# A change to a kernel

A Trainium2 kernel in Tile. Each change is traced through the code before it is run; then its result is given, and at the end why.

## The kernel

This version passes the check below.

~~~python
from contextlib import ExitStack
import heapq
import concourse.bass as bass
import concourse.tile as tile
from concourse import mybir
from concourse.masks import make_identity
from concourse._compat import with_exitstack
F32 = mybir.dt.float32
BF16 = mybir.dt.bfloat16
I32 = mybir.dt.int32
AF = mybir.ActivationFunctionType
ALU = mybir.AluOpType
AX = mybir.AxisListType
PSUM = bass.MemoryType.PSUM
P = 128
FAR = -(2.0**100)
LOWEST = -3.0e38
EPS = 1e-5
PE, DVE, ACT, POOL, SP = range(5)
LAG = {PE: 230, DVE: 140, ACT: 150, POOL: 100, SP: 4000}
SLOTS = {"b8": (8, 3), "b4": (11, 4), "b2": (12, 4), "b1": (10, 2), "ps": (8, 2), "tiny": (1000, 0)}
DEPTH = 3
PERIOD = 110000
class Later:
    def __init__(self, kind, name, shape, dtype=F32):
        self.kind, self.name, self.shape, self.dtype = kind, name, shape, dtype
        self.real = None
        self.log = []
        self.left = 0
        self.owner = None
    def __getitem__(self, index):
        index = index if isinstance(index, tuple) else (index,)
        box = []
        for k, n in enumerate(self.shape):
            i = index[k] if k < len(index) else slice(None)
            box.append((i, i + 1) if isinstance(i, int) else i.indices(n)[:2])
        return Ref(self, index, tuple(box))
    @property
    def all(self):
        return self[()]
class Ref:
    def __init__(self, of, index, box, views=()):
        self.of, self.index, self.box, self.views = of, index, box, views
    def view(self, f):
        return Ref(self.of, self.index, self.box, self.views + (f,))
    def ap(self):
        a = self.of.real[self.index] if self.index else self.of.real
        for f in self.views:
            a = f(a)
        return a
class Piece:
    __slots__ = ("engine", "ns", "run", "after", "then", "waits", "ready", "tiles", "key", "graph", "start", "tail", "args")
class Plan:
    def __init__(self):
        self.graphs = []
    def begin(self):
        self.pieces = []
        self.graphs.append(self.pieces)
    def add(self, engine, ns, outs, ins, run, holds=()):
        p = Piece()
        p.engine, p.ns, p.run, p.graph = engine, ns, run, len(self.graphs) - 1
        p.then, p.tiles, p.waits, p.ready, p.tail = [], [], 0, 0, 0
        p.args = [*outs, *ins]
        p.after = {}
        for refs, writes in ((ins, False), (outs, True)):
            for r in refs:
                if not isinstance(r, Ref):
                    continue
                t = r.of
                if t.kind == "":
                    continue
                if t.owner is None:
                    t.owner = p
                elif t.owner is not p:
                    p.after[id(t.owner)] = t.owner
                for box, q, wrote in t.log:
                    if (writes or wrote) and q is not p and all(a < d and c < b for (a, b), (c, d) in zip(box, r.box)):
                        p.after[id(q)] = q
                if writes:
                    t.log = [
                        e for e in t.log if not all(c <= a and b <= d for (a, b), (c, d) in zip(e[0], r.box))
                    ]
                t.log.append((r.box, p, writes))
                if t not in p.tiles:
                    p.tiles.append(t)
                    t.left += 1
        for t in holds:
            t.owner = p
            t.left += 1
            p.tiles.append(t)
        for q in p.after.values():
            q.then.append(p)
        self.pieces.append(p)
    def order(self):
        for b, pieces in enumerate(self.graphs):
            for p in reversed(pieces):
                p.tail = p.ns + max(
                    (q.tail + (LAG[p.engine] if q.engine != p.engine else 0) for q in p.then), default=0
                )
            for n, p in enumerate(pieces):
                p.waits = len(p.after)
                p.key = (b * PERIOD - p.tail, b, n)
        free = {k: n for k, (n, _) in SLOTS.items()}
        held = [dict.fromkeys(SLOTS, 0) for _ in self.graphs]
        undone = [len(g) for g in self.graphs]
        ready = [[] for _ in LAG]
        idle = [True] * len(LAG)
        events, n, oldest, admitted, done = [], 0, 0, 0, []
        def admit():
            nonlocal admitted
            while admitted < len(self.graphs) and admitted < oldest + DEPTH:
                for p in self.graphs[admitted]:
                    if p.waits == 0:
                        heapq.heappush(ready[p.engine], (p.key, p))
                admitted += 1
        def may(p):
            need = {}
            for t in p.tiles:
                if t.owner is p:
                    need[t.kind] = need.get(t.kind, 0) + 1
            for k, c in need.items():
                rest = free[k] - c
                if rest < 0:
                    return None
                if p.graph != oldest and rest < SLOTS[k][1] - held[oldest][k]:
                    return None
            return need
        admit()
        now = 0
        while True:
            for e in range(len(LAG)):
                if not idle[e]:
                    continue
                back = []
                while ready[e]:
                    key, p = heapq.heappop(ready[e])
                    need = may(p)
                    if need is None:
                        back.append((key, p))
                        continue
                    for k, c in need.items():
                        free[k] -= c
                        held[p.graph][k] += c
                    p.start = now
                    done.append(p)
                    idle[e] = False
                    n += 1
                    heapq.heappush(events, (now + p.ns, 0, n, e, None))
                    heapq.heappush(events, (now + p.ns + LAG[e], 1, n, e, p))
                    for q in p.then:
                        if q.engine == e:
                            n += 1
                            heapq.heappush(events, (now + p.ns, 2, n, e, q))
                    break
                for x in back:
                    heapq.heappush(ready[e], x)
            if not events:
                break
            now = events[0][0]
            while events and events[0][0] == now:
                _, kind, _, e, p = heapq.heappop(events)
                if kind == 0:
                    idle[e] = True
                    continue
                arrived = [p] if kind == 2 else [q for q in p.then if q.engine != e]
                for q in arrived:
                    q.waits -= 1
                    if q.waits == 0 and q.graph < admitted:
                        heapq.heappush(ready[q.engine], (q.key, q))
                if kind == 1:
                    for t in p.tiles:
                        t.left -= 1
                        if t.left == 0:
                            free[t.kind] += 1
                            held[p.graph][t.kind] -= 1
                    undone[p.graph] -= 1
                    while oldest < len(self.graphs) and undone[oldest] == 0:
                        oldest += 1
                        admit()
        if oldest < len(self.graphs):
            left = [p for p in self.graphs[oldest] if p not in done]
            raise RuntimeError(f"the plan is stuck: {free} {held[oldest]} {[[(t.name, t.kind) for t in p.tiles] + [p.waits] for p in left[:6]]}")
        self.end = now
        return done
@with_exitstack
def gat_stack(
    ctx: ExitStack,
    tc: tile.TileContext,
    x: bass.AP,
    adj: bass.AP,
    w0: bass.AP,
    a0: bass.AP,
    mlp1_w: bass.AP,
    mlp1_b: bass.AP,
    mlp2_w: bass.AP,
    mlp2_b: bass.AP,
    w_fc: bass.AP,
    a_fc: bass.AP,
    w_hand: bass.AP,
    a_hand: bass.AP,
    w2: bass.AP,
    a2: bass.AP,
    w3: bass.AP,
    a3: bass.AP,
    out: bass.AP,
):
    nc = tc.nc
    B, N, D = x.shape
    NT = N // P
    KD = D // P
    H = a0.shape[0]
    HD = D // H
    F = mlp1_w.shape[1]
    KF = F // P
    HF = F // 2
    const = ctx.enter_context(tc.tile_pool(name="const", bufs=1))
    sb = ctx.enter_context(tc.tile_pool(name="sb", bufs=1))
    small = ctx.enter_context(tc.tile_pool(name="small", bufs=8))
    ps = ctx.enter_context(tc.tile_pool(name="ps", bufs=SLOTS["ps"][0], space=PSUM))
    def sized(kind, name, shape, dtype=F32):
        return sb.tile(shape, dtype, name=name, tag=kind, bufs=SLOTS[kind][0])
    def take(t):
        if t.kind == "ps":
            t.real = ps.tile(t.shape, t.dtype, name=t.name, tag="ps")
        elif t.kind == "tiny":
            t.real = small.tile(t.shape, t.dtype, name=t.name)
        else:
            t.real = sized(t.kind, t.name, t.shape, t.dtype)
    ident = const.tile([P, P], F32, name="ident")
    make_identity(nc, ident)
    ones = const.tile([P, 2], F32, name="ones")
    nc.gpsimd.memset(ones, 1.0)
    minus1 = const.tile([P, 1], F32, name="minus1")
    nc.gpsimd.memset(minus1, -1.0)
    neg_half = const.tile([P, NT], F32, name="neg_half")
    nc.gpsimd.memset(neg_half, -0.5)
    def load_w(w, name, extra=0):
        k = w.shape[0] // P
        n = w.shape[1]
        t = const.tile([P, k, n + extra], F32, name=name)
        nc.sync.dma_start(out=t[:, :, :n], in_=w.rearrange("(k p) n -> p k n", p=P))
        return t
    def fold(dst, wt, n_heads, hd, a_row, which):
        for k in range(wt.shape[1]):
            prod = sized("b2", "prod", [P, n_heads, hd])
            nc.vector.tensor_tensor(
                prod,
                wt[:, k, : n_heads * hd].rearrange("p (h d) -> p h d", h=n_heads),
                a_row[:, :, which, :],
                ALU.mult,
            )
            nc.vector.tensor_reduce(dst[:, k, :], prod, AX.X, ALU.add)
    def bcast_row(a, n_heads, hd, name):
        t = sized("b4", "a_row_" + name, [P, n_heads, 2, hd])
        nc.scalar.dma_start(
            out=t.rearrange("p h s d -> p (h s d)"),
            in_=a.rearrange("x y -> (x y)").rearrange("(o n) -> o n", o=1).to_broadcast([P, n_heads * 2 * hd]),
        )
        return t
    w0x = load_w(w0, "w0x", 2 * H)
    ar = bcast_row(a0, H, HD, "0")
    fold(w0x[:, :, D : D + H], w0x, H, HD, ar, 0)
    fold(w0x[:, :, D + H : D + 2 * H], w0x, H, HD, ar, 1)
    adj_sb = sized("b8", "adj_sb", [P, NT, N], I32)
    nc.sync.dma_start(out=adj_sb, in_=adj.rearrange("(t p) j -> p t j", p=P))
    def transposed(m, name):
        mT = const.tile([P, NT, N], BF16, name="farT_" + name)
        for jt in range(NT):
            tr = ps.tile([P, N], F32, name="tr", tag="ps")
            for it in range(NT):
                nc.tensor.transpose(
                    tr[:, it * P : (it + 1) * P], m[:, it, jt * P : (jt + 1) * P], ident
                )
            nc.vector.tensor_copy(mT[:, jt, :], tr)
        return mT
    def masks(op, name):
        m = sized("b8", "m_" + name, [P, NT, N])
        nc.vector.tensor_scalar(m, adj_sb, 0.0, FAR, op, ALU.mult)
        some = const.tile([P, NT], F32, name="some_" + name)
        nc.vector.tensor_reduce(some, m, AX.X, ALU.max)
        lift = const.tile([P, NT], F32, name="lift_" + name)
        nc.vector.tensor_scalar(lift, some, -1.0, None, ALU.mult)
        nc.vector.tensor_scalar(some, some, 0.0, None, ALU.is_equal)
        mT = transposed(m, name)
        near = sized("b8", "near_" + name, [P, NT, N])
        far = const.tile([P, NT, N], BF16, name="far_" + name)
        for t in range(NT):
            nc.vector.tensor_scalar(near[:, t, :], m[:, t, :], some[:, t : t + 1], None, ALU.mult)
        nc.vector.tensor_copy(far, near)
        return m, mT, near, far, some, lift
    _, farT_nz, near, far_nz, some, lift_nz = masks(ALU.is_equal, "nz")
    farT_some = transposed(near, "some")
    m_pos, farT_pos, _, far_pos, _, lift_pos = masks(ALU.is_le, "pos")
    m_self = sized("b8", "m_self", [P, NT, N])
    nc.gpsimd.affine_select(
        out=m_self,
        in_=m_pos,
        pattern=[[P, NT], [-1, N]],
        compare_op=ALU.not_equal,
        fill=0.0,
        base=0,
        channel_multiplier=1,
    )
    farT_self = transposed(m_self, "self")
    w1 = load_w(mlp1_w, "w1")
    b1 = const.tile([P, KF], F32, name="b1")
    nc.scalar.dma_start(out=b1, in_=mlp1_b.rearrange("(k p) -> p k", p=P))
    wfc = const.tile([P, KF, 2, HF + 1], F32, name="wfc")
    for g in range(2):
        nc.sync.dma_start(
            out=wfc[:, :, g, :HF], in_=w_fc[:, g * HF : (g + 1) * HF].rearrange("(k p) n -> p k n", p=P)
        )
    ar = bcast_row(a_fc, 1, F, "fc")
    for s in range(2):
        for k in range(KF):
            prod = sized("b2", "prod", [P, 2, HF])
            nc.vector.tensor_tensor(
                prod,
                wfc[:, k, :, :HF],
                ar[:, 0, s, :].rearrange("p (g d) -> p g d", g=2),
                ALU.mult,
            )
            nc.vector.tensor_reduce(
                wfc[:, k, s, HF : HF + 1], prod.rearrange("p g d -> p (g d)"), AX.X, ALU.add
            )
    wm2 = load_w(mlp2_w, "wm2")
    b2 = const.tile([P, KD], F32, name="b2")
    nc.scalar.dma_start(out=b2, in_=mlp2_b.rearrange("(k p) -> p k", p=P))
    def load_gat(w, a, name):
        t = load_w(w, name, 2)
        ar = bcast_row(a, 1, D, name)
        fold(t[:, :, D : D + 1], t, 1, D, ar, 0)
        fold(t[:, :, D + 1 : D + 2], t, 1, D, ar, 1)
        return t
    whx = load_gat(w_hand, a_hand, "whx")
    w2x = load_gat(w2, a2, "w2x")
    w3x = load_gat(w3, a3, "w3x")
    plan = Plan()
    do = plan.add
    def dve(n):
        return 70 + 1.04 * n
    def act(n, pointers=0):
        return 45 + 0.9 * n + 80 * pointers
    def mm_ns(n):
        return 2 * max(110, 4 + 0.83 * n)
    def copy(engine, dst, src, n):
        if engine == ACT:
            do(ACT, act(n), [dst], [src], nc.scalar.copy)
        else:
            do(DVE, dve(n), [dst], [src], nc.vector.tensor_copy)
    def transposes(dst, srcs, holds=()):
        def run(o, *parts):
            return [nc.tensor.transpose(o[:, n * P : (n + 1) * P], a, ident) for n, a in enumerate(parts)]
        do(PE, 110 * len(srcs), [dst], srcs, run, holds)
    def product(dst, lhs, rhs, n, holds=()):
        nk = len(lhs)
        def run(o, *parts):
            return [
                nc.tensor.matmul(o, lhsT=parts[k], rhs=parts[nk + k], start=(k == 0), stop=(k == nk - 1))
                for k in range(nk)
            ]
        do(PE, nk * mm_ns(n), [dst], lhs + rhs, run, holds)
    def whole(t):
        r = Later("", "", t.shape)
        r.real = t
        return r
    W0, W1, WFC, WM2, WH, W2, W3 = (whole(t) for t in (w0x, w1, wfc, wm2, whx, w2x, w3x))
    def layernorm_relu_T(xt):
        stats = Later("tiny", "stats", [P, NT, 6])
        mv = Later("tiny", "mv", [P, NT, 2])
        rstd = Later("tiny", "rstd", [P, NT])
        shift = Later("tiny", "shift", [P, NT])
        h = Later("b4", "h", [P, NT, D])
        hT = Later("b4", "hT", [P, KD, N])
        for t in range(NT):
            do(DVE, 312, [stats[:, t, :]], [xt[:, t, :]], nc.vector.bn_stats)
        for t in range(NT):
            do(DVE, 90, [mv[:, t, :]], [stats[:, t, :]], nc.vector.bn_aggr)
        do(POOL, 200, [rstd.all], [mv[:, :, 1]], lambda o, a: nc.gpsimd.tensor_scalar(o, a, EPS, None, ALU.add))
        do(POOL, 1020, [rstd.all], [rstd.all], lambda o, a: nc.gpsimd.tensor_tensor(o, a, neg_half, ALU.pow))
        do(
            DVE,
            95,
            [shift.all],
            [mv[:, :, 0], rstd.all],
            lambda o, a, b: nc.vector.scalar_tensor_tensor(o, a, -1.0, b, ALU.mult, ALU.mult),
        )
        for t in range(NT):
            do(
                ACT,
                493,
                [h[:, t, :]],
                [xt[:, t, :], shift[:, t : t + 1], rstd[:, t : t + 1]],
                lambda o, a, m, s: nc.scalar.activation(o, a, AF.Relu, bias=m, scale=s),
            )
        for k in range(KD):
            tr = Later("ps", "tr", [P, N])
            transposes(tr.all, [h[:, t, k * P : (k + 1) * P] for t in range(NT)], () if k else [hT])
            copy(ACT if k % 2 == 0 else DVE, hT[:, k, :], tr.all, N)
        return hT
    def spread(cols, holds=()):
        row = Later("ps", "row", [P, N])
        transposes(row.all, [cols(t).view(lambda a: a.to_broadcast([P, P])) for t in range(NT)], holds)
        return row
    def peaks(t_col, far, peak):
        row = spread(t_col)
        for it in range(NT):
            left = Later("b1", "left", [P, N], BF16)
            def run(o, junk, a, it=it):
                return nc.vector.tensor_tensor_reduce(
                    out=junk,
                    in0=a,
                    in1=far[:, it, :],
                    scale=1.0,
                    scalar=LOWEST,
                    op0=ALU.add,
                    op1=ALU.max,
                    accum_out=o,
                )
            do(DVE, 700, [peak(it), left.all], [row.all], run)
    def score_columns(s, t, peak, lift, slope, shape):
        u, top, ca, cb, cc, ct = (Later("tiny", n, [P, *shape]) for n in ("u", "top", "ca", "cb", "cc", "ct"))
        stt = nc.vector.scalar_tensor_tensor
        do(DVE, 95, [u.all], [s, peak], lambda o, a, b: nc.vector.tensor_tensor(o, a, b, ALU.add))
        do(DVE, 95, [top.all], [u.all], lambda o, a: stt(o, a, slope, a, ALU.mult, ALU.max))
        if lift is not None:
            do(DVE, 95, [top.all], [top.all], lambda o, a: nc.vector.tensor_tensor(o, a, lift, ALU.subtract))
        do(DVE, 95, [ca.all], [s, top.all], lambda o, a, b: nc.vector.tensor_tensor(o, a, b, ALU.subtract))
        do(DVE, 95, [cb.all], [s, top.all], lambda o, a, b: stt(o, a, slope, b, ALU.mult, ALU.subtract))
        do(POOL, 200, [cc.all], [t], lambda o, a: nc.gpsimd.tensor_scalar(o, a, 1.0 - slope, None, ALU.mult))
        do(POOL, 200, [ct.all], [t], lambda o, a: nc.gpsimd.tensor_scalar(o, a, slope, None, ALU.mult))
        return ca, cb, cc, ct
    def weights_T(ca, cb, cc, ct, farT, even):
        rb = Later("b2", "rb", [P, N])
        pt = Later("b8", "pt", [P, NT, N])
        row_b = spread(cb, [rb, pt])
        copy(ACT, rb.all, row_b.all, N)
        row_a = spread(ca)
        for jt in range(NT):
            y = Later("b2", "y", [P, N])
            do(
                DVE,
                655,
                [y.all],
                [row_a.all, cc(jt), rb.all],
                lambda o, a, c, b: nc.vector.scalar_tensor_tensor(o, a, c, b, ALU.add, ALU.max),
            )
            if even:
                g = Later("b2", "g", [P, N])
                def mask(o, g, c, y, jt=jt):
                    return [
                        nc.gpsimd.tensor_scalar(g, farT[:, jt, :], 1.0, c, ALU.mult, ALU.add),
                        nc.gpsimd.tensor_tensor(o, y, g, ALU.add),
                    ]
                do(POOL, 1880, [y.all, g.all], [ct(jt), y.all], mask)
                do(ACT, 536, [pt[:, jt, :]], [y.all], lambda o, a: nc.scalar.activation(o, a, AF.Exp))
            else:
                def mask(o, y, jt=jt):
                    return nc.gpsimd.tensor_tensor(o, y, farT[:, jt, :], ALU.add)
                do(POOL, 1224, [y.all], [y.all], mask)
                do(
                    ACT,
                    624,
                    [pt[:, jt, :]],
                    [y.all, ct(jt)],
                    lambda o, a, c: nc.scalar.activation(o, a, AF.Exp, bias=c),
                )
        return pt
    def project(srcT, wx, n, holds=()):
        nk = srcT.shape[1]
        for t in range(NT):
            mm = Later("ps", "mm", [P, n])
            product(
                mm.all,
                [srcT[:, k, t * P : (t + 1) * P] for k in range(nk)],
                [wx(k) for k in range(nk)],
                n,
                holds if t == 0 else (),
            )
            yield t, mm
    def gat(srcT, wx, far, farT, lift, slope, own, finish):
        v = Later("b4", "v", [P, NT, D + 3])
        do(POOL, 80, [v[:, :, 0:1]], [srcT.all], lambda o, _: nc.gpsimd.memset(o, 1.0))
        for t, mm in project(srcT, lambda k: wx[:, k, : D + 2], D + 2):
            copy(ACT if t % 2 == 0 else DVE, v[:, t, 1 : D + 3], mm.all, D + 2)
        peak = Later("tiny", "peak", [P, NT])
        peaks(lambda t: v[:, t, D + 2 : D + 3], far, lambda it: peak[:, it : it + 1])
        if own:
            do(DVE, 95, [peak.all], [peak.all], lambda o, a: nc.vector.tensor_tensor(o, a, lift, ALU.subtract))
            do(
                DVE,
                95,
                [peak.all],
                [peak.all, v[:, :, D + 2]],
                lambda o, a, b: nc.vector.tensor_tensor(o, a, b, ALU.max),
            )
        cols = score_columns(v[:, :, D + 1], v[:, :, D + 2], peak.all, None if own else lift, slope, [NT])
        pt = weights_T(*(lambda t, c=c: c[:, t : t + 1] for c in cols), farT, not own)
        for it in range(NT):
            mm = Later("ps", "mm", [P, D + 1])
            product(
                mm.all,
                [pt[:, jt, it * P : (it + 1) * P] for jt in range(NT)],
                [v[:, jt, : D + 1] for jt in range(NT)],
                D + 1,
            )
            rden = Later("tiny", "rden", [P, 1])
            do(DVE, 90, [rden.all], [mm[:, 0:1]], nc.vector.reciprocal)
            finish(it, mm[:, 1 : D + 1], rden.all)
    def gat_heads(srcT, wx, far, farT, slope, finish):
        v = Later("b4", "vh", [P, NT, H, HD + 1])
        st = Later("tiny", "st", [P, 2, H, NT])
        do(POOL, 80, [v[:, :, :, 0:1]], [srcT.all], lambda o, _: nc.gpsimd.memset(o, 1.0))
        for t, mm in project(srcT, lambda k: wx[:, k, : D + 2 * H], D + 2 * H):
            copy(ACT, v[:, t, :, 1 : HD + 1], mm[:, :D].view(lambda a: a.rearrange("p (h d) -> p h d", h=H)), D)
            do(
                DVE,
                95,
                [st[:, :, :, t]],
                [mm[:, D : D + 2 * H].view(lambda a: a.rearrange("p (s h) -> p s h", s=2))],
                nc.vector.tensor_copy,
            )
        z = Later("b4", "zh", [P, NT, H, HD])
        peak = Later("tiny", "peak_h", [P, H, NT])
        for hd in range(H):
            peaks(lambda t: st[:, 1, hd, t : t + 1], far, lambda it: peak[:, hd, it : it + 1])
        cols = score_columns(st[:, 0], st[:, 1], peak.all, None, slope, [H, NT])
        for hd in range(H):
            pt = weights_T(*(lambda t, c=c: c[:, hd, t : t + 1] for c in cols), farT, False)
            mm = Later("ps", "mmh", [P, NT, HD + 1])
            for it in range(NT):
                product(
                    mm[:, it, :],
                    [pt[:, jt, it * P : (it + 1) * P] for jt in range(NT)],
                    [v[:, jt, hd, :] for jt in range(NT)],
                    HD + 1,
                    () if hd or it else [z],
                )
            rden = Later("tiny", "rdenh", [P, NT, 1])
            do(DVE, 100, [rden.all], [mm[:, :, 0:1]], nc.vector.reciprocal)
            do(
                DVE,
                95,
                [rden[:, :, 0]],
                [rden[:, :, 0]],
                lambda o, a: nc.vector.tensor_tensor(o, a, some, ALU.mult),
            )
            do(
                DVE,
                335,
                [z[:, :, hd, :]],
                [mm[:, :, 1 : HD + 1], rden.all],
                lambda o, a, r: nc.vector.tensor_tensor(o, a, r.to_broadcast([P, NT, HD]), ALU.mult),
            )
        for it in range(NT):
            finish(it, z[:, it].view(lambda a: a.rearrange("p h d -> p (h d)")), 1.0)
    def full_gat_T(srcT):
        stt = nc.vector.scalar_tensor_tensor
        hfc = Later("b8", "hfc", [P, NT, 2, HF + 1])
        for g in range(2):
            for t, mm in project(srcT, lambda k: WFC[:, k, g, :], HF + 1, () if g else [hfc]):
                copy(ACT if t % 2 == 0 else DVE, hfc[:, t, g, :], mm.all, HF + 1)
        s, t = hfc[:, :, 0, HF], hfc[:, :, 1, HF]
        row = spread(lambda t: hfc[:, t, 1, HF : HF + 1])
        tmax = Later("tiny", "tmax", [P, 1])
        do(DVE, dve(N), [tmax.all], [row.all], lambda o, a: nc.vector.tensor_reduce(o, a, AX.X, ALU.max))
        c = Later("tiny", "c", [P, 4, NT])
        u = Later("tiny", "uf", [P, NT])
        top = Later("tiny", "topf", [P, NT])
        do(DVE, 95, [u.all], [s, tmax.all], lambda o, a, m: nc.vector.tensor_scalar(o, a, m, None, ALU.add))
        do(DVE, 95, [top.all], [u.all], lambda o, a: stt(o, a, 0.2, a, ALU.mult, ALU.max))
        do(DVE, 95, [c[:, 0, :]], [u.all, top.all], lambda o, a, b: nc.vector.tensor_tensor(o, a, b, ALU.subtract))
        do(DVE, 95, [c[:, 1, :]], [u.all, top.all], lambda o, a, b: stt(o, a, 0.2, b, ALU.mult, ALU.subtract))
        do(DVE, 95, [c[:, 2, :]], [t, tmax.all], lambda o, a, m: nc.vector.tensor_scalar(o, a, m, None, ALU.subtract))
        do(DVE, 95, [c[:, 3, :]], [c[:, 2, :]], lambda o, a: nc.vector.tensor_scalar(o, a, 0.2, None, ALU.mult))
        do(ACT, 120, [c.all], [c.all], lambda o, a: nc.scalar.activation(o, a, AF.Exp))
        pt = Later("b8", "ptf", [P, NT, N])
        r_row = spread(lambda t: c[:, 0, t : t + 1], [pt])
        q_row = spread(lambda t: c[:, 1, t : t + 1])
        for jt in range(NT):
            ra = Later("b2", "ra", [P, N])
            do(
                ACT,
                570,
                [ra.all],
                [r_row.all, c[:, 2, jt : jt + 1]],
                lambda o, a, k: nc.scalar.activation(o, a, AF.Copy, scale=k),
            )
            do(
                DVE,
                665,
                [pt[:, jt, :]],
                [q_row.all, c[:, 3, jt : jt + 1], ra.all],
                lambda o, a, k, b: stt(o, a, k, b, ALU.mult, ALU.max),
            )
        dn = Later("ps", "dn", [P, NT, 2])
        for it in range(NT):
            product(dn[:, it, :], [pt[:, jt, it * P : (it + 1) * P] for jt in range(NT)], [whole(ones).all] * NT, 2)
        rden = Later("tiny", "rdenf", [P, NT])
        do(DVE, 95, [rden.all], [dn[:, :, 0]], nc.vector.reciprocal)
        rd = Later("b2", "rd", [P, N])
        rd_row = spread(lambda t: rden[:, t : t + 1], [rd])
        copy(ACT, rd.all, rd_row.all, N)
        for f in range(KF):
            mm = Later("ps", "mm", [P, N])
            g, at = divmod(f * P, HF)
            product(
                mm.all, [hfc[:, jt, g, at : at + P] for jt in range(NT)], [pt[:, jt, :] for jt in range(NT)], N
            )
            z = Later("b2", "zf", [P, N])
            e = Later("b2", "ef", [P, N])
            o = srcT[:, f, :]
            do(DVE, 600, [z.all], [mm.all, rd.all], lambda o, a, b: nc.vector.tensor_tensor(o, a, b, ALU.mult))
            do(ACT, 536, [e.all], [z.all], lambda o, a: nc.scalar.activation(o, a, AF.Exp))
            do(DVE, 340, [e.all], [e.all], lambda o, a: nc.vector.tensor_scalar(o, a, 1.0, None, ALU.min))
            do(ACT, 624, [e.all], [e.all], lambda o, a: nc.scalar.activation(o, a, AF.Exp, bias=minus1))
            do(DVE, 602, [z.all], [z.all, o], lambda o, a, b: stt(o, a, 0.0, b, ALU.max, ALU.add))
            do(DVE, 602, [o], [e.all, z.all], lambda o, a, b: stt(o, a, -1.0, b, ALU.add, ALU.add))
    def dense_relu_T(srcT, w, b, name, kind):
        nk, nf = srcT.shape[1], w.shape[2] // P
        o = Later(kind, name, [P, nf, N])
        for f in range(nf):
            mm = Later("ps", "mm", [P, N])
            product(
                mm.all, [w[:, k, f * P : (f + 1) * P] for k in range(nk)], [srcT[:, k, :] for k in range(nk)], N, () if f else [o]
            )
            def run(o, a, f=f):
                return nc.scalar.activation(o, a, AF.Relu, bias=b[:, f : f + 1])
            do(ACT, 580, [o[:, f, :]], [mm.all], run)
        return o
    def exp_and_relu(z, scale):
        e, r = Later("b1", "ez", [P, D]), Later("b1", "rz", [P, D])
        ns = 360 if isinstance(scale, Ref) else 306
        for o, f in ((e, AF.Exp), (r, AF.Relu)):
            do(ACT, ns, [o.all], [z, scale], lambda o, a, s=scale, f=f: nc.scalar.activation(o, a, f, scale=s))
        return e.all, r.all
    def add_elu(xt):
        def finish(it, z, scale):
            stt = nc.vector.scalar_tensor_tensor
            e, r = exp_and_relu(z, scale)
            xi = xt[:, it, :]
            do(DVE, 335, [e], [e, xi], lambda o, a, b: stt(o, a, 1.0, b, ALU.min, ALU.add))
            do(DVE, 335, [xi], [r, e], lambda o, a, b: stt(o, a, -1.0, b, ALU.add, ALU.add))
        return finish
    def add_relu_elu_elu(xt, res):
        def finish(it, z, scale):
            stt = nc.vector.scalar_tensor_tensor
            e, r = exp_and_relu(z, scale)
            xi = xt[:, it, :]
            do(DVE, 233, [e], [e], lambda o, a: nc.vector.tensor_scalar(o, a, 1.0, None, ALU.min))
            do(ACT, 408, [e], [e], lambda o, a: nc.scalar.activation(o, a, AF.Exp, bias=minus1))
            do(POOL, 707, [r], [r, res[:, it, :]], lambda o, a, b: nc.gpsimd.tensor_tensor(o, a, b, ALU.add))
            do(DVE, 343, [e], [e, r], lambda o, a, b: stt(o, a, -1.0, b, ALU.add, ALU.add))
            do(DVE, 343, [xi], [e, xi], lambda o, a, b: stt(o, a, 0.0, b, ALU.max, ALU.add))
        return finish
    def add_relu(xt):
        def finish(it, z, scale):
            r = Later("b1", "rz", [P, D])
            xi = xt[:, it, :]
            do(ACT, 360, [r.all], [z, scale], lambda o, a, s: nc.scalar.activation(o, a, AF.Relu, scale=s))
            do(POOL, 707, [xi], [xi, r.all], lambda o, a, b: nc.gpsimd.tensor_tensor(o, a, b, ALU.add))
        return finish
    for b in range(B):
        plan.begin()
        xt = Later("b4", "xt", [P, NT, D])
        def load(o, b=b):
            return nc.sync.dma_start(out=o, in_=x[b].rearrange("(t p) f -> p t f", p=P))
        def store(a, b=b):
            return nc.sync.dma_start(out=out[b].rearrange("(t p) f -> p t f", p=P), in_=a)
        do(SP, 100, [xt.all], [], load)
        hT = layernorm_relu_T(xt)
        gat_heads(hT, W0, far_nz, farT_some, 0.2, add_elu(xt))
        hT = layernorm_relu_T(xt)
        o1 = dense_relu_T(hT, W1, b1, "out1T", "b8")
        full_gat_T(o1)
        o3 = dense_relu_T(o1, WM2, b2, "out3T", "b4")
        res = Later("b4", "res", [P, NT, D])
        for t in range(0, NT, 2):
            tr = Later("ps", "tr", [P, 2 * D])
            transposes(
                tr.all, [o3[:, k, (t + i) * P : (t + i + 1) * P] for i in range(2) for k in range(KD)], () if t else [res]
            )
            copy(ACT, res[:, t : t + 2, :], tr.all.view(lambda a: a.rearrange("p (i f) -> p i f", i=2)), 2 * D)
        gat(o3, WH, far_pos, farT_pos, lift_pos, 0.2, False, add_relu_elu_elu(xt, res))
        hT = layernorm_relu_T(xt)
        gat(hT, W2, far_pos, farT_self, lift_pos, 0.2, True, add_elu(xt))
        hT = layernorm_relu_T(xt)
        gat(hT, W3, far_nz, farT_nz, lift_nz, 0.01, False, add_relu(xt))
        do(SP, 100, [], [xt.all], store)
    last = {}
    for p in plan.order():
        for t in p.tiles:
            if t.owner is p and t.real is None:
                take(t)
        made = p.run(*(r.ap() if isinstance(r, Ref) else r for r in p.args))
        for i in made if isinstance(made, list) else [made]:
            if p.engine in last:
                tc.add_manual_dep(
                    i.ins,
                    last[p.engine].ins.name,
                    mybir.DependencyInfo(mybir.DependencyClass.NoSync, mybir.DependencyReason.DATA),
                    reason="the plan",
                )
            last[p.engine] = i
_INS = [
    "x",
    "adj",
    "L0_gnn_W",
    "L0_gnn_a",
    "L1_gnn_mlp1_w",
    "L1_gnn_mlp1_b",
    "L1_gnn_mlp2_w",
    "L1_gnn_mlp2_b",
    "L1_gnn_W_fc",
    "L1_gnn_a_fc",
    "L1_gnn_W_hand",
    "L1_gnn_a_hand",
    "L2_gnn_W",
    "L2_gnn_a",
    "L3_gnn_W",
    "L3_gnn_a",
]
def kernel(**inputs):
    import numpy as _np
    import concourse.bacc as _bacc
    import concourse.tile as _tile
    from concourse import mybir as _mybir
    from concourse.bass_utils import run_bass_kernel_spmd as _run
    nc = _bacc.Bacc("TRN2", target_bir_lowering=False, num_devices=1)
    arrays, args = {}, []
    for name in _INS:
        a = _np.ascontiguousarray(inputs[name])
        arrays[f"in_{name}_dram"] = a
        args.append(
            nc.dram_tensor(f"in_{name}_dram", a.shape, _mybir.dt.from_np(a.dtype), kind="ExternalInput").ap()
        )
    args.append(nc.dram_tensor("out_0_dram", inputs["x"].shape, F32, kind="ExternalOutput").ap())
    with _tile.TileContext(nc) as tc:
        gat_stack(tc, *args)
    r = _run(nc, [arrays], core_ids=[0])
    return r.results[0]["out_0_dram"]
~~~

## The check

Each version is built for the chip and then run in the instruction-level simulator with its race detector on. The run must end, and the outputs must be finite and agree with the reference within bounds. A version can fail by a data race, a semaphore race, a deadlock, NaN or inf, wrong values, a read of memory that it has not written, or a refusal by the build. The simulator fills memory that was never written with NaN and refuses most reads of bytes that still belong to an earlier tile. Tile gives a tile its slot at its first write; tiles of one tag take their slots in the order in which the code first writes them, while other ready work may be reordered; a deadlock over slots is found when the kernel is built.

## Change 1, to the kernel above

~~~diff
--- before.py
+++ after.py
@@ -18,8 +18,8 @@
 EPS = 1e-5
 PE, DVE, ACT, POOL, SP = range(5)
 LAG = {PE: 230, DVE: 140, ACT: 150, POOL: 100, SP: 4000}
-SLOTS = {"b8": (8, 3), "b4": (11, 4), "b2": (12, 4), "b1": (10, 2), "ps": (8, 2), "tiny": (1000, 0)}
-DEPTH = 3
+SLOTS = {"b8": (8, 2), "b4": (12, 4), "b2": (14, 4), "b1": (10, 2), "ps": (8, 0), "tiny": (1000, 0)}
+DEPTH = 4
 PERIOD = 110000
 class Later:
     def __init__(self, kind, name, shape, dtype=F32):
@@ -49,15 +49,32 @@
             a = f(a)
         return a
 class Piece:
-    __slots__ = ("engine", "ns", "run", "after", "then", "waits", "ready", "tiles", "key", "graph", "start", "tail", "args")
+    __slots__ = ("engine", "ns", "run", "after", "then", "waits", "ready", "tiles", "key", "graph", "start", "tail", "args", "port")
+class Clock:
+    WINDOW, LOW, HIGH = 3413, 0.4, 0.93
+    def __init__(self):
+        self.window, self.busy, self.rate = 0, 0.0, 1.0
+    def take(self, now, ns):
+        t = now
+        while ns > 1e-6:
+            while (self.window + 1) * self.WINDOW <= t:
+                share = self.busy / self.WINDOW
+                self.rate = 0.5 if share < self.LOW else 1.0 if share >= self.HIGH else self.rate
+                self.window, self.busy = self.window + 1, 0.0
+            d = min((self.window + 1) * self.WINDOW - t, ns / self.rate)
+            self.busy += d
+            ns -= d * self.rate
+            t += d
+        return t - now
 class Plan:
     def __init__(self):
         self.graphs = []
     def begin(self):
         self.pieces = []
         self.graphs.append(self.pieces)
-    def add(self, engine, ns, outs, ins, run, holds=()):
+    def add(self, engine, ns, outs, ins, run, holds=(), port=None):
         p = Piece()
+        p.port = engine == POOL if port is None else port
         p.engine, p.ns, p.run, p.graph = engine, ns, run, len(self.graphs) - 1
         p.then, p.tiles, p.waits, p.ready, p.tail = [], [], 0, 0, 0
         p.args = [*outs, *ins]
@@ -105,6 +122,8 @@
         undone = [len(g) for g in self.graphs]
         ready = [[] for _ in LAG]
         idle = [True] * len(LAG)
+        port = 0
+        clock = Clock()
         events, n, oldest, admitted, done = [], 0, 0, 0, []
         def admit():
             nonlocal admitted
@@ -134,7 +153,7 @@
                 back = []
                 while ready[e]:
                     key, p = heapq.heappop(ready[e])
-                    need = may(p)
+                    need = None if p.port and port > now else may(p)
                     if need is None:
                         back.append((key, p))
                         continue
@@ -142,15 +161,18 @@
                         free[k] -= c
                         held[p.graph][k] += c
                     p.start = now
+                    ns = clock.take(now, p.ns) if e == PE else p.ns
+                    if p.port:
+                        port = now + ns
                     done.append(p)
                     idle[e] = False
                     n += 1
-                    heapq.heappush(events, (now + p.ns, 0, n, e, None))
-                    heapq.heappush(events, (now + p.ns + LAG[e], 1, n, e, p))
+                    heapq.heappush(events, (now + ns, 0, n, e, None))
+                    heapq.heappush(events, (now + ns + LAG[e], 1, n, e, p))
                     for q in p.then:
                         if q.engine == e:
                             n += 1
-                            heapq.heappush(events, (now + p.ns, 2, n, e, q))
+                            heapq.heappush(events, (now + ns, 2, n, e, q))
                     break
                 for x in back:
                     heapq.heappush(ready[e], x)
@@ -215,7 +237,7 @@
     HF = F // 2
     const = ctx.enter_context(tc.tile_pool(name="const", bufs=1))
     sb = ctx.enter_context(tc.tile_pool(name="sb", bufs=1))
-    small = ctx.enter_context(tc.tile_pool(name="small", bufs=8))
+    small = ctx.enter_context(tc.tile_pool(name="small", bufs=7))
     ps = ctx.enter_context(tc.tile_pool(name="ps", bufs=SLOTS["ps"][0], space=PSUM))
     def sized(kind, name, shape, dtype=F32):
         return sb.tile(shape, dtype, name=name, tag=kind, bufs=SLOTS[kind][0])
@@ -452,12 +474,12 @@
                         nc.gpsimd.tensor_scalar(g, farT[:, jt, :], 1.0, c, ALU.mult, ALU.add),
                         nc.gpsimd.tensor_tensor(o, y, g, ALU.add),
                     ]
-                do(POOL, 1880, [y.all, g.all], [ct(jt), y.all], mask)
+                do(POOL, 1940, [y.all, g.all], [ct(jt), y.all], mask)
                 do(ACT, 536, [pt[:, jt, :]], [y.all], lambda o, a: nc.scalar.activation(o, a, AF.Exp))
             else:
                 def mask(o, y, jt=jt):
                     return nc.gpsimd.tensor_tensor(o, y, farT[:, jt, :], ALU.add)
-                do(POOL, 1224, [y.all], [y.all], mask)
+                do(POOL, 1120, [y.all], [y.all], mask)
                 do(
                     ACT,
                     624,
@@ -612,10 +634,10 @@
             o = srcT[:, f, :]
             do(DVE, 600, [z.all], [mm.all, rd.all], lambda o, a, b: nc.vector.tensor_tensor(o, a, b, ALU.mult))
             do(ACT, 536, [e.all], [z.all], lambda o, a: nc.scalar.activation(o, a, AF.Exp))
-            do(DVE, 340, [e.all], [e.all], lambda o, a: nc.vector.tensor_scalar(o, a, 1.0, None, ALU.min))
+            do(DVE, 340, [e.all], [e.all], lambda o, a: nc.vector.tensor_scalar(o, a, 1.0, None, ALU.min), port=True)
             do(ACT, 624, [e.all], [e.all], lambda o, a: nc.scalar.activation(o, a, AF.Exp, bias=minus1))
-            do(DVE, 602, [z.all], [z.all, o], lambda o, a, b: stt(o, a, 0.0, b, ALU.max, ALU.add))
-            do(DVE, 602, [o], [e.all, z.all], lambda o, a, b: stt(o, a, -1.0, b, ALU.add, ALU.add))
+            do(DVE, 602, [z.all], [z.all, o], lambda o, a, b: stt(o, a, 0.0, b, ALU.max, ALU.add), port=True)
+            do(DVE, 602, [o], [e.all, z.all], lambda o, a, b: stt(o, a, -1.0, b, ALU.add, ALU.add), port=True)
     def dense_relu_T(srcT, w, b, name, kind):
         nk, nf = srcT.shape[1], w.shape[2] // P
         o = Later(kind, name, [P, nf, N])
@@ -639,19 +661,19 @@
             stt = nc.vector.scalar_tensor_tensor
             e, r = exp_and_relu(z, scale)
             xi = xt[:, it, :]
-            do(DVE, 335, [e], [e, xi], lambda o, a, b: stt(o, a, 1.0, b, ALU.min, ALU.add))
-            do(DVE, 335, [xi], [r, e], lambda o, a, b: stt(o, a, -1.0, b, ALU.add, ALU.add))
+            do(DVE, 335, [e], [e, xi], lambda o, a, b: stt(o, a, 1.0, b, ALU.min, ALU.add), port=True)
+            do(DVE, 335, [xi], [r, e], lambda o, a, b: stt(o, a, -1.0, b, ALU.add, ALU.add), port=True)
         return finish
     def add_relu_elu_elu(xt, res):
         def finish(it, z, scale):
             stt = nc.vector.scalar_tensor_tensor
             e, r = exp_and_relu(z, scale)
             xi = xt[:, it, :]
-            do(DVE, 233, [e], [e], lambda o, a: nc.vector.tensor_scalar(o, a, 1.0, None, ALU.min))
+            do(DVE, 233, [e], [e], lambda o, a: nc.vector.tensor_scalar(o, a, 1.0, None, ALU.min), port=True)
             do(ACT, 408, [e], [e], lambda o, a: nc.scalar.activation(o, a, AF.Exp, bias=minus1))
             do(POOL, 707, [r], [r, res[:, it, :]], lambda o, a, b: nc.gpsimd.tensor_tensor(o, a, b, ALU.add))
-            do(DVE, 343, [e], [e, r], lambda o, a, b: stt(o, a, -1.0, b, ALU.add, ALU.add))
-            do(DVE, 343, [xi], [e, xi], lambda o, a, b: stt(o, a, 0.0, b, ALU.max, ALU.add))
+            do(DVE, 343, [e], [e, r], lambda o, a, b: stt(o, a, -1.0, b, ALU.add, ALU.add), port=True)
+            do(DVE, 343, [xi], [e, xi], lambda o, a, b: stt(o, a, 0.0, b, ALU.max, ALU.add), port=True)
         return finish
     def add_relu(xt):
         def finish(it, z, scale):
~~~

### Trace

1. The hunks in order.
   - `SLOTS` and `DEPTH`: b8 reserve 3 to 2, b4 11 to 12 slots, b2 12 to 14 slots, ps reserve 2 to 0, and graphs in flight 3 to 4.
   - `Piece` gains `port`, a class `Clock` appears, and `add` takes `port=None`.
   - `order` gets `port` and `clock`, a port test ahead of `may`, and `ns` in place of `p.ns` in the events.
   - The pool `small` goes from 8 to 7 bufs per name.
   - The two POOL mask durations become 1940 and 1120.
   - DVE pieces in `full_gat_T`, `add_elu` and `add_relu_elu_elu` get `port=True`.
   - No device operand, view, dtype or engine changes.

2. Shapes come first, since space grows. `dve(N)` and the 602 ns entries give N = 512 and NT = 4. The 335 to 336 ns entries give D = 256. A `b8` of 8 KiB for `out1T` gives F = 512, KF = 4, HF = 256. H is not printed; H = 4 is taken as a working value and tested against the pool change in step 4.

3. Does the work memory fit? Sizes are per partition, rounded to 32 bytes.
   - b8: the largest tile is `hfc`, 4*2*257*4 = 8224; 8 slots give 65792.
   - b4: `vh` is 4*4*65*4 = 4160 and `v` is 4144, padded to 4160; 12 slots give 49920.
   - b2: 14*2048 = 28672. b1: 10*1024 = 10240.
   - The pool `sb` totals 154624.

4. The constants follow.
   - `ident` 512; `ones`, `minus1`, `neg_half` 96; `w0x` 2*264*4 = 2112.
   - Four `farT_*` 16384; two `far_*` 8192; four `some`/`lift` 128.
   - `w1` 4096; `b1` and `b2` 64; `wfc` 8224; `wm2` 4096; three `load_gat` tiles of 2080, 6240.
   - The sum is 50144.

   The small names at H = 4: `stats` 96, `mv`, `rstd`, `shift` 96, the six score tiles 384, `peak` 32, `st` 128, `peak_h` 64, `rden`, `rdenh`, `tmax` 96, `c` 64, `uf`, `topf`, `rdenf` 96. That is 1056, times 7 = 7392. The total is 154624 + 50144 + 7392 = 212160. The Trainium skill's SBUF page gives 224 KiB less 16 KiB of descriptor scratch, so 212992, which leaves 832 bytes. With 8 bufs the total would be 213216 and overflow, which fits the hunk that lowers the count. H = 8 would overflow, so the sum rests on H = 4 or less; the margin is thin.

5. Can 7 buffers per small name block the fixed engine order? The plan counts `tiny` as 1000 slots, so it never holds back for them. At most four graphs are unfinished (`admitted < oldest + DEPTH`). Within a graph the layers are chained through `xt`, so `stats`, `ca`, `cb`, `cc`, `ct`, `st` and `c` have about one live tile each, four in all. `rden` is made per row tile, up to four per graph. Each live `rden` is accompanied by its `mm`, because `exp_and_relu` or `add_relu` reads both, and `ps` has 8 slots. An eighth live `rden` would need all eight PSUM slots in finish stages at once, with no spread row or projection held. That is barely reachable, and the readers run on ACT soon after the reciprocal.

6. Is the new event loop sound? `port = now + ns` is the same expression as the end event `(now + ns, 0, ...)`. When that event is popped `port > now` is false and every idle engine is tried again, so a deferred piece always gets another trial. A refused piece goes to `back` and is pushed again. First trip: `port` is 0, so the `POOL` memset or add starts at once. In the middle, a DVE `port=True` piece refused behind a 1940 ns mask lets the DVE take its next ready entry. At the end, events outlast every port interval.

7. Does `Clock.take` terminate? Take a call at now = 3400 with 440 ns and rate 1: d = min(13, 440) = 13, t = 3413, 427 remain. The window then advances, and share below 0.4 sets the rate to 0.5, so the rest takes 854 ns. The rate is never 0, and PE calls arrive in rising time, so `window` only advances. Float times cause no heap comparison of pieces: keys end in the unique `(b, n)`, and two events with equal `n` differ in kind.

8. Could an altered order break data dependences? A piece enters `ready` only when `waits` is 0, and `p.after` is built from overlapping boxes as before. Pieces are emitted in `done` order, so each writer is traced before its readers. Tile then derives its own semaphores from that trace. A tile's slot is counted free only after `t.left` reaches 0, by which point all its accessors stand earlier in `done`; the order of first writes respects 8, 12, 14, 10 and 8 live tiles. The manual dependences point backward along that list, which excludes a cycle among them.

9. Can the plan itself get stuck, ending in `the plan is stuck`? In `full_gat_T` one graph holds `out1T`, `hfc` and `ptf`, three b8 tiles, while the reserve is now 2. Four graphs each holding `out1T` and `hfc` would use all 8 and none could take `ptf`. This needs all four in the same layer at once. The keys are `b * PERIOD - p.tail`, so each older graph is favoured by 110000 ns, and that pushes the graphs into different layers. Elsewhere a `pt` is released after its head's products with no further b8 needed.

10. With ps reserve 0, could younger graphs hold all eight banks? Most rows are drained by ACT copies or by DVE pieces needing a b2 or b1 slot. A block needs eight younger PSUM tiles whose consumers all wait, for example for b2 or b1 slots; the `y` tiles that are out are read by POOL and ACT pieces mostly needing no new slot. `g` takes one more, and that chain still finishes unless all younger slots are at `y` or at other b2 tiles that wait, such as `rb`. The printed lines do not exclude it; priority makes it unlikely.

11. Are the new durations or port marks visible on the chip? They only feed `order`. The DVE pieces marked have SBUF operands throughout. The Trainium skill's SBUF page describes the shared DVE and GpSimd pair as an exclusive lock that makes the loser wait, which affects time and not data.

12. Weighing. Arithmetic is untouched, and the reordering is covered by `p.after` and Tile's tracking. The riskiest changes are the 832 byte margin, closed by the byte sum, and the lower b8 and ps reserves, closed only in likelihood by the staggered keys. The forecast is a pass, with a stuck plan over b8 or ps as the main alternative.

Verdict before the run: it passes the check (chance of passing: 87 in 100).

### Result

The version passed the check. It also gave the right result on a Trainium2 chip.

## Why change 1 passed

A near version was refused by the build:

~~~text
ValueError: Not enough space for pool "small" with 8.25 kb per partition, max_allocated=0 in MemoryType.SB. There was 7.875 kb per partition left
  Pool allocated at kernel.py:251
  line 772, in kernel: gat_stack(tc, *args)
~~~

From that version to this one:

~~~diff
--- before.py
+++ after.py
@@ -52,27 +52,18 @@
     __slots__ = ("engine", "ns", "run", "after", "then", "waits", "ready", "tiles", "key", "graph", "start", "tail", "args", "port")
 class Clock:
-    W = 3413
-    def __init__(self, model=True):
-        self.w, self.busy, self.full, self.model, self.half = 0, 0.0, True, model, 0
-    def roll(self, now):
-        while (self.w + 1) * self.W <= now:
-            u = self.busy / self.W
-            if not self.full: self.half += 1
-            self.full = u >= 0.4 if self.full else u >= 0.93
-            self.busy = 0.0
-            self.w += 1
+    WINDOW, LOW, HIGH = 3413, 0.4, 0.93
+    def __init__(self):
+        self.window, self.busy, self.rate = 0, 0.0, 1.0
     def take(self, now, ns):
-        if not self.model: return ns
         t = now
-        left = ns
-        while left > 0:
-            self.roll(t)
-            end = (self.w + 1) * self.W
-            rate = 1.0 if self.full else 0.5
-            d = min(end - t, left / rate)
+        while ns > 1e-6:
+            while (self.window + 1) * self.WINDOW <= t:
+                share = self.busy / self.WINDOW
+                self.rate = 0.5 if share < self.LOW else 1.0 if share >= self.HIGH else self.rate
+                self.window, self.busy = self.window + 1, 0.0
+            d = min((self.window + 1) * self.WINDOW - t, ns / self.rate)
             self.busy += d
-            left -= d * rate
+            ns -= d * self.rate
             t += d
-            if left < 1e-6: break
         return t - now
 class Plan:
@@ -133,5 +124,5 @@
         idle = [True] * len(LAG)
         port = 0
-        clock = self.clock = Clock()
+        clock = Clock()
         events, n, oldest, admitted, done = [], 0, 0, 0, []
         def admit():
@@ -171,7 +162,5 @@
                         held[p.graph][k] += c
                     p.start = now
-                    ns = p.ns
-                    if e == PE:
-                        ns = clock.take(now, ns)
+                    ns = clock.take(now, p.ns) if e == PE else p.ns
                     if p.port:
                         port = now + ns
@@ -249,5 +238,5 @@
     const = ctx.enter_context(tc.tile_pool(name="const", bufs=1))
     sb = ctx.enter_context(tc.tile_pool(name="sb", bufs=1))
-    small = ctx.enter_context(tc.tile_pool(name="small", bufs=8))
+    small = ctx.enter_context(tc.tile_pool(name="small", bufs=7))
     ps = ctx.enter_context(tc.tile_pool(name="ps", bufs=SLOTS["ps"][0], space=PSUM))
     def sized(kind, name, shape, dtype=F32):
~~~

The tightest place is SBUF space. `SLOTS` grows b4 from 11 to 12 slots and b2 from 12 to 14, adding 4160 + 2*2048 = 8256 bytes per partition to the pool `sb`.

The near version kept `bufs=8` for the pool `small`. Its message says the pool needs 8.25 kb and 7.875 kb is left. In bytes, 8448 = 8*1056 against 8064, so it was 384 short. With `small = ctx.enter_context(tc.tile_pool(name="small", bufs=7))` the pool needs 7*1056 = 7392, which fits with 672 to spare. The kernel before the change also had `bufs=8`; there the smaller b4 and b2 counts protected it. The message gives the space rule. The 1056 comes from the names and shapes in the code with H = 4, and the message confirms it.

Fewer buffers could block the fixed engine order, since `tiny` counts 1000 slots. The build found no deadlock. Data order is kept because a piece is ready only once the pieces in its `p.after`, found from overlapping boxes, are done, and Tile adds its own semaphores. The stuck-plan test `if oldest < len(self.graphs)` did not fire. The `Clock` rewrite keeps the near version's window and rate rules, and `Clock` feeds only planned times.

The trace in hindsight. Step 4 decided it: its sum predicted that 8 buffers overflow and 7 fit, and the message confirms 1056 bytes per buffer.

Step 4 is false in "leaves 832 bytes": the message gives 8064 - 7392 = 672. Step 12 repeats it in "the 832 byte margin". The trace's listed tiles leave 212992 - 204768 = 8224 for `small`, 160 more than the message; the printed lines do not show what takes those 160.

Step 6 is false in saying that on the first trip the `POOL` memset or add "starts at once": both depend on earlier pieces, and only the SP `load` pieces have `waits` 0 then. Its conclusion stands, since `port` is still 0 when the first POOL piece becomes ready.

Steps 2 and 4 rested on inferred sizes, among them H = 4. Steps 5, 9 and 10 rested on likelihood. The pass settles for these inputs that the plan is not stuck and that 7 buffers give no deadlock.

To carry over. When a change raises the slot counts of large SBUF tags, add all pools in bytes per partition and check that the last pool allocated still fits. If its buffer count is cut to make room, check the live tiles per name against the new count.
